# A change to a kernel

A Trainium2 kernel in raw Bass for eight cores. Each change is traced through the code before it is run; then its result is given, and at the end why.

## The inputs

From the reference program:

~~~python
kernel_name = 'mk_hybrid_d1_jaxref_r8_91c56b'
~~~

The reference program's inputs, by name, type and shape, before any split over the cores:

~~~text
L0_attn_a_x: float32 [16, 256, 128]
L0_attn_a_W_attn: float32 [128, 384]
L0_attn_a_W_proj: float32 [128, 128]
L0_attn_b_W_in: float32 [128, 512]
L0_attn_b_conv_w: float32 [4, 1, 256]
L0_attn_b_conv_b: float32 [256]
L0_attn_b_W_x: float32 [256, 96]
L0_attn_b_W_dt: float32 [64, 256]
L0_attn_b_b_dt: float32 [256]
L0_attn_b_A_log: float32 [256, 16]
L0_attn_b_D: float32 [256]
L0_attn_b_W_out: float32 [256, 128]
L0_ffn_w_freq_real: float32 [128, 128]
L0_ffn_w_freq_imag: float32 [128, 128]
L0_ffn_bias: float32 [128]
~~~

## The kernel

This version passes the check below. Parts that the changes do not touch are left out, as marked.

~~~python
from contextlib import ExitStack
import numpy as np
import concourse.bass as bass
from concourse import mybir
F32 = mybir.dt.float32
BF16 = mybir.dt.bfloat16
ALU = mybir.AluOpType
ACT = mybir.ActivationFunctionType
AX = mybir.AxisListType
NCORES = 8
P = 128
B, T, C = 16 // NCORES, 256, 128
TT = T // P
NH, HS, NL = 16, 8, 64
NP = NH // 2
# ... lines 16 to 18 left out
ZC = NL + HS
VC = 2 * HS
DI, DT = 256, 2
NS, RK, KC = 16, 64, 4
NQ = 2
NU = NS // NQ
PARTS = 3
NBC = 2 * PARTS * NS
# ... lines 27 to 29 left out
SPARE = B - 1
POOL_UNITS = (range(NU), range(NU - 1))
WIDE = 7
EPS = 1e-5
# ... lines 34 to 85 left out
TAB, TABW = table_layout(("ident", P), ("eps", 1), ("one", 1), ("qmask", HH), ("kmask", HH),
                         ("part1", 1), ("part2", 1), ("pick", 2 * NS), ("halfsum", P))
DFT, DFTW = table_layout(("cos", C), ("sin", C), ("nsin", C), ("icos", C), ("insin", C))
def shape_tables():
# ... lines 90 to 100 left out
    put("eps", EPS)
    put("one", 1.0)
    r = np.arange(P)[:, None]
    put("part1", -((r % (PARTS * NS) // NS >= 1) & (r < NBC)).astype(np.float32))
    put("part2", -((r % (PARTS * NS) // NS >= 2) & (r < NBC)).astype(np.float32))
    n = np.arange(2 * NS)[None, :]
    put("pick", (r < NBC) & (r // (PARTS * NS) == n // NS) & (r % NS == n % NS))
    angle = 2 * np.pi * (np.outer(p, p) % C) / C
# ... lines 109 to 111 left out
    put_dft("icos", -0.5 * np.cos(angle) / C)
    put_dft("insin", 0.5 * np.sin(angle) / C)
    return tab, dft
def steps_of(engine):
    for word in ORDER[engine].split():
        step, b = word.split("/")
        step, _, n = step.partition(".")
        yield step, int(b), int(n or 0)
class Link:
    def __init__(self, sem):
        self.sem, self.n = sem, 0
    def __call__(self, eng, ins):
        self.n += 1
        ins.then_inc(self.sem, 1)
        eng.wait_ge(self.sem, self.n)
def hybrid_layer_kernel(nc, x, W_attn, W_proj, W_in, conv_w, conv_b, W_x, W_dt, b_dt, A_log, D, W_out,
                        w_re, w_im, bias, tab, dft, out):
    ctx = ExitStack()
    with ctx:
        def sb(name, shape, dt=F32):
            return ctx.enter_context(nc.sbuf_tensor(name, shape, dt))
        def each(name, shape, dt=F32):
            return [sb(f"{name}_{b}", shape, dt) for b in range(B)]
        tb = sb("tb", [P, TABW])
        df = sb("df", [P, DFTW])
        pick_s = sb("pick_s", [P, 2, NS, P], BF16)
        wqkv = sb("wqkv", [P, 3 * C])
        wproj = sb("wproj", [P, C])
        turned = sb("turned", [P, 1 + DT, P])
        wprojT, woutT = turned[:, 0, :], turned[:, 1:1 + DT, :]
        win = sb("win", [P, 2 * DI])
        convw_b = sb("convw_b", [P, KC, P])
        wconv = sb("wconv", [P, KC, P])
        taps = sb("taps", [P, KC])
        convb, nconvb = sb("convb", [P, DT]), sb("nconvb", [P, DT])
        wx = sb("wx", [P, DT, RK + 2 * NS])
        wxT = sb("wxT", [RK, DT, P])
        wbc = sb("wbc", [P, DT, 2, PARTS, NS])
        wdt = sb("wdt", [RK, DI])
        wxdt = sb("wxdt", [P, DT, DI])
        bdt = sb("bdt", [P, DT])
        negA = sb("negA", [P, DT, NS])
        dskip = sb("dskip", [P, DT])
        ddiag = sb("ddiag", [P, DT, P])
        wout = sb("wout", [P, DT, C])
        wre = sb("wre", [P, P])
        wim = sb("wim", [P, P])
        fT = sb("fT", [P, 2, P])
        ffnM = sb("ffnM", [P, C])
        foldedM = sb("foldedM", [P, 1 + DT, C])
        projM, outM = foldedM[:, 0, :], foldedM[:, 1:1 + DT, :]
        bias_b = sb("bias_b", [P, C])
        idle = sb("idle", [P, 512], BF16)
        def const(name):
            return tb[:, TAB[name][0]:TAB[name][1]]
        def wave(name):
            return df[:, DFT[name][0]:DFT[name][1]]
        ident = const("ident")
        SC = DT * NQ * T
        arena = each("arena", [P, 8 * SC])
# ... lines 172 to 175 left out
        EN = [a.rearrange("p (q t) -> p q t", t=T) for a in part(NP * T)]
        ENT = [a.rearrange("p (q t m) -> p q t m", q=NP, t=TT) for a in part(NP * T)]
        ELT = [a.rearrange("p (t q m) -> p t q m", q=NP, t=TT) for a in part(NP * T)]
# ... lines 179 to 184 left out
        work = each("work", [P, 4 * NP * ZC])
        Kw, Yz, Sz, Gz = ([a[:, n * NP * ZC:(n + 1) * NP * ZC].rearrange("p (q c) -> p q c", c=ZC) for a in work]
# ... lines 187 to 189 left out
        xin = sb("xin", [P, B, TT, C])
        xT = each("xT", [P, T])
        a_xn = each("a_xn", [P, TT, C])
        a_xT = each("a_xT", [P, T])
        xpool = each("xpool", [P, NL])
        qkT = each("qkT", [P, 2, T])
        v1 = each("v1", [P, TT, NH, VC])
        wT = each("wT", [P, 2, P])
        qz = each("qz", [P, HH, NL])
        kz = each("kz", [P, HH, NL])
        klu = each("klu", [P, NL])
        nmaxK, sumK, rsumK = each("nmaxK", [P, NP]), each("sumK", [P, NP]), each("rsumK", [P, NP])
        nmaxN, rsumN = each("nmaxN", [P, NP]), each("rsumN", [P, NP])
        den, rden = each("den", [P, NP]), each("rden", [P, NP])
        nmaxL = each("nmaxL", [P, NH])
        zp = each("zp", [P, NP, 2, VC])
# ... lines 206 to 213 stand in the diff
        u, sres = each("u", [P, DT, T]), each("sres", [P, DT, T])
        spe, delta, du = each("spe", [P, DT, T]), each("delta", [P, DT, T]), each("du", [P, DT, T])
        bcf = each("bcf", [NBC, T])
        bch = each("bch", [NBC, T], BF16)
# ... lines 218 to 227 stand in the diff
        def bank(b, k):
            return PS[:, 4 * b + k, :]
        def pairs(b):
            return banks(b, 2, 2).rearrange("p e (q m) -> p (e q) m", m=P)
        def first_column(j):
            return NL if j == NITER - 1 else 0
        def sem(name):
            return ctx.enter_context(nc.semaphore(name))
        once = """xT_ps xT_ready a_xn_ready a_xT_ps a_xT_ready xpool_ready lm_ps qz_ready klu_ready kz_ready
            k_ps k_ready q_ps q_ready v_ps v_ready K_ps K_sub K_exp K_ready cs_ps den_ready nv_ps w_ready Y0_ps
            wT_ps wT_ready zp_ready Ls_ps y_ps yT_ready proj_ps f_ps x1_ready x1b_ready x2_ready
            m_xn_ready m_xT_ps m_xT_ready x2T_ps x2T_ready v1_ps conv1_ready conv_ps ve_ready ve_cut vgate_ready u_ready
            res_ps re_ready re_cut rgate_ready sres_ready dt_ps spe_ready spe_cut sp_ready delta_ready
            bc_ps bc_hi bc_ready dA_zero ym_ready out_ps g_ps x3_ready x3b_ready x4_ready""".split()
        S = {n: sem(n) for n in once}
        var_ready = [sem(f"var_ready{n}") for n in range(4)]
        rs_ready = [sem(f"rs_ready{n}") for n in range(4)]
# ... lines 245 to 252 stand in the diff
        heads_go = sem("heads_go")
        block = ctx.enter_context(nc.Block())
        @block.sync
        def _(sp):
            sp.dma_start(xin[:, :, :, :], x.rearrange("b (t p) c -> p b t c", p=P)).then_inc(I["x_in"], 16)
            sp.dma_start(tb[:, :], tab).then_inc(I["tab_in"], 16)
            sp.dma_start(wqkv[:, :], W_attn).then_inc(I["qkv_in"], 16)
            for dst, src in ((df[:, :], dft), (wre[:, :], w_re), (wim[:, :], w_im), (wproj[:, :], W_proj),
                             (wout[:, :, :], W_out.rearrange("(t p) c -> p t c", p=P)),
                             (bias_b[:, :], bias.rearrange("(a c) -> a c", a=1).broadcast_to([P, C]))):
                sp.dma_start(dst, src).then_inc(I["ffn_in"], 16)
            for dst, src in ((wx[:, :, :], W_x.rearrange("(t p) r -> p t r", p=P)), (wdt[:, :], W_dt),
                             (win[:, :], W_in),
                             (convw_b[:, :, :], conv_w[:, :, 0:P].rearrange("k a d -> a k d").broadcast_to([P, KC, P])),
                             (negA[:, :, :], A_log.rearrange("(t p) n -> p t n", p=P))):
                sp.dma_start(dst, src).then_inc(I["mamba_in"], 16)
            sp.dma_start(taps[:, :], conv_w[:, :, P:DI].rearrange("k a p -> p (k a)"),
                         allow_slow_non_contiguous=True).then_inc(I["mamba_in"], 16)
            for dst, src in ((convb, conv_b), (bdt, b_dt), (dskip, D)):
                sp.dma_start(dst[:, :], src.rearrange("(t p) -> p t", p=P),
                             allow_slow_non_contiguous=True).then_inc(I["mamba_in"], 16)
            for b in range(B):
                sp.wait_ge(S["x4_ready"], b + 1)
                sp.dma_start(out[b].rearrange("(t p) c -> p t c", p=P), x4[b][:, :, :]).then_inc(I["x_out"], 16)
            sp.wait_ge(I["x_out"], 16 * B)
        @block.tensor
        def _(pe):
            def turn(dst, src, done):
                for t in range(TT):
                    mm = pe.transpose(dst[:, t * P:(t + 1) * P], src[:, t, :], ident)
                mm.then_inc(done, 1)
            def project(dst, *terms):
                for t in range(TT):
                    for n, (xT, w) in enumerate(terms):
                        mm = pe.matmul(dst[:, t * C:(t + 1) * C], xT[:, t * P:(t + 1) * P], w,
                                       start=(n == 0), stop=(n == len(terms) - 1))
                return mm
            def keep_busy(dst, n):
                for _ in range(n):
                    pe.matmul(dst[:, :], idle[:, 0:P], idle[:, :], start=True, stop=True)
            def turn_x(b, _):
                turn(bank(b, 3), xin[:, b], S["xT_ps"])
            def turn_xn(b, _):
# ... lines 296 to 298 left out
                for k in range(2):
                    for t in range(TT):
                        mm = pe.transpose(bank(b, k)[:, t * P:(t + 1) * P], a_xn[b][:, t, :], ident)
                mm.then_inc(S["a_xT_ps"], 1)
            def landmarks(b):
                pe.wait_ge(I["qkv_in"], 16)
                pe.wait_ge(S["xpool_ready"], b + 1)
                pe.wait_ge(S["xT_ready"], b + 1)
                for n in range(2):
                    mm = pe.matmul(bank(b, 2 + n)[:, 0:NL], wqkv[:, n * C:(n + 1) * C], xpool[b][:, :],
                                   start=True, stop=True)
                mm.then_inc(S["lm_ps"], 1)
            def k_rows(b):
                pe.wait_ge(S["a_xT_ready"], b + 1)
                pe.matmul(bank(b, 0)[:, 0:T], wqkv[:, C:2 * C], a_xT[b][:, :], start=True, stop=True
                          ).then_inc(S["k_ps"], 1)
            def q_rows(b):
                pe.matmul(bank(b, 1)[:, 0:T], wqkv[:, 0:C], a_xT[b][:, :], start=True, stop=True
                          ).then_inc(S["q_ps"], 1)
            def v_rows(b, _):
                pe.wait_ge(S["k_ready"], b + 1)
                project(bank(b, 0), (a_xT[b], wqkv[:, 2 * C:3 * C])).then_inc(S["v_ps"], 1)
# ... lines 321 to 346 left out
            def turn_N(b, j):
                pe.wait_ge(E["N_exp"][b], j + 1)
                for s in range(2):
                    for i in range(2):
                        for t in range(TT):
# ... lines 352 to 354 left out
            def column_sums(b, _):
                pe.wait_ge(S["K_ready"], b + 1)
                pe.wait_ge(E["NT_out"][b], 1)
                pe.matmul(bank(b, 0), const("halfsum"), Kw[b][:, :, 0:NL], start=True, stop=True
                          ).then_inc(S["cs_ps"], 1)
            def N_values(b, _):
                pe.wait_ge(E["NT_out"][b], 2)
                pe.wait_ge(E["NT_out_v"][b], 2)
                for g in range(2):
                    for t in range(TT):
                        for c in range(4):
                            q = 4 * g + c
                            mm = pe.matmul(bank(b, 1)[32 * c:32 * c + 32, g * P:(g + 1) * P],
                                           v1[b][:, t, 2 * q:2 * q + 2, :], ENT[b][:, q, t, :],
                                           start=(t == 0), stop=(t == TT - 1))
# ... lines 370 to 375 left out
            def by_head(b, lhs, rhs, c0, done):
                order = [(s, 4 * s + p) for p in range(4) for s in range(2)]
                order += [(1 - s, 4 * s + p) for p in range(4) for s in range(2)]
                pe.sem_inc(heads_go, 1)
                for s, q in order:
                    h = slice(s * NL, (s + 1) * NL)
                    mm = pe.matmul(pairs(b)[h, q, c0:ZC], lhs[b][h, q, 0:NL], rhs[b][h, q, c0:ZC],
                                   start=True, stop=True)
                mm.then_inc(done, 1)
            def first_Y(b, _):
                keep_busy(bank(b, 2), IDLE["Y0"][b])
                pe.wait_ge(S["w_ready"], b + 1)
                by_head(b, Kw, Kw, 0, S["Y0_ps"])
            def square(b, j):
                pe.wait_ge(E["Y_ready"][b], j + 1)
                keep_busy(bank(b, 2), IDLE["square"][NITER * b + j])
                by_head(b, Yz, Yz, 0, E["sq_ps"][b])
# ... lines 393 to 399 stand in the diff
                    pe.wait_ge(S["den_ready"], b + 1)
                    pe.wait_ge(S["w_ready"], b + 1)
                    if b == SPARE:
                        pe.wait_ge(I["projM_sb"], 1)
                        pe.wait_ge(I["dt_sb"], 1)
                else:
                    pe.wait_ge(E["LT_out"][b], t)
                pe.sem_inc(heads_go, 1)
                for s in range(2):
# ... lines 409 to 422 left out
            def L_sums(b, _):
                pe.wait_ge(E["LT_out"][b], TT)
# ... lines 425 to 436 left out
            def turn_m(b, _):
                keep_busy(bank(b, 0), IDLE["norm"][b])
                pe.wait_ge(S["m_xn_ready"], b + 1)
                turn(bank(b, 0), m_xn[b], S["m_xT_ps"])
            def conv(b, _):
# ... lines 442 to 444 left out
                if b == 0:
                    pe.wait_ge(I["wconv_ready"], 1)
# ... lines 447 to 459 left out
            def turn_x2(b, _):
                pe.wait_ge(S["x2_ready"], b + 1)
                turn(bank(b, 1), x2[b], S["x2T_ps"])
# ... lines 463 to 478 left out
            def pick(b, k, s):
                for n in range(NQ):
                    mm = pe.matmul(bank(b, 1)[:, n * T:(n + 1) * T], pick_s[:, s, NQ * k + n, :], bcs[b][:, :],
                                   start=True, stop=True)
                return mm
            def pick_b(b, k):
# ... lines 485 to 489 left out
                pick(b, k, 0).then_inc(E["b_ps"][b], 1)
            def pick_c(b, k):
                pe.wait_ge(E["dBu_ready"][b], k + 1)
                pick(b, k, 1).then_inc(E["c_ps"][b], 1)
# ... lines 494 to 516 left out
            def turn_weights(b, _):
                pe.wait_ge(I["ffn_in"], 16 * NFFN)
                pe.wait_ge(I["mamba_in"], 16 * NMAMBA)
# ... lines 520 to 523 left out
                    pe.transpose(bank(SPARE, 1)[:, (1 + d) * P:(2 + d) * P], wout[:, d, :], ident)
                for d in range(DT):
                    pe.transpose(bank(SPARE, 0)[0:RK, (2 + d) * P:(3 + d) * P], wx[:, d, 0:RK], ident)
                re, im = bank(SPARE, 0)[:, 0:P], bank(SPARE, 0)[:, P:2 * P]
                pe.matmul(re, wre[:, :], wave("cos"), start=True, stop=False)
                pe.matmul(re, wim[:, :], wave("sin"), start=False, stop=True)
                pe.matmul(im, wim[:, :], wave("cos"), start=True, stop=False)
                pe.matmul(im, wre[:, :], wave("nsin"), start=False, stop=True).then_inc(I["turned_ps"], 1)
            def fold_back(b, _):
# ... lines 533 to 543 stand in the diff
                for d in range(DT):
                    mm = pe.matmul(bank(SPARE, 0)[:, (1 + d) * P:(2 + d) * P], woutT[:, d, :], ffnM[:, :],
                                   start=True, stop=True)
                mm.then_inc(I["projM_ps"], 1)
            def landmarks_k_q(b, _):
                landmarks(b)
                k_rows(b)
                q_rows(b)
            pe.wait_ge(I["idle_ready"], 1)
            keep_busy(bank(1, 2), IDLE["x"][0])
            pe.wait_ge(I["tab_in"], 16)
            pe.wait_ge(I["x_in"], 16)
# ... lines 556 to 558 left out
                     first_ffn, "norm": turn_m, "conv": conv, "res": residual, "x2T": turn_x2, "delta": delta_rows, "bc":
                     bc_rows, "b": pick_b, "c": pick_c, "sum": sum_states, "out": project_out, "g": second_ffn,
                     "turn_weights": turn_weights, "fold_back": fold_back, "fold_projections": fold_projections}
            for step, b, n in steps_of("PE"):
                steps[step](b, n)
        @block.scalar
        def _(act):
            act.preload_act_table_set("natural_log_exp_and_others")
            def copy(dst, src, scale=1.0):
# ... lines 568 to 583 stand in the diff
            def a_xT_out(b, _):
                act.wait_ge(S["a_xT_ps"], b + 1)
                copy(a_xT[b][:, :], bank(b, 0)[:, 0:T], scale=-0.5).then_inc(S["a_xT_ready"], 1)
            def klu_out(b):
                act.wait_ge(S["lm_ps"], b + 1)
                copy(klu[b][:, :], bank(b, 3)[:, 0:NL], scale=-0.5 / POOLED).then_inc(S["klu_ready"], 1)
            def k_out(b):
                act.wait_ge(S["k_ps"], b + 1)
                copy(qkT[b][:, 1, :], bank(b, 0)[:, 0:T]).then_inc(S["k_ready"], 1)
            def q_out(b, _):
                act.wait_ge(S["q_ps"], b + 1)
                copy(qkT[b][:, 0, :], bank(b, 1)[:, 0:T]).then_inc(S["q_ready"], 1)
# ... lines 596 to 602 stand in the diff
                act.wait_ge(S["K_sub"], b + 1)
                act.activation(Kw[b][:, :, 0:NL], Kw[b][:, :, 0:NL], ACT.Exp).then_inc(S["K_exp"], 1)
            def N_exp(b, j):
                act.wait_ge(E["N_max"][b], j + 1)
                for n in range(4):
                    s, i = n // 2, n % 2
                    ins = act.activation(EN[b][:, 4 * s + 2 * j + i, :], bank(b, 2 * j + s)[:, i * T:(i + 1) * T],
                                         ACT.Exp, bias=nmaxN[b][:, 4 * j + n:4 * j + n + 1])
                ins.then_inc(E["N_exp"][b], 1)
            def NT_out(b, j):
                act.wait_ge(E["NT_ps"][b], j + 1)
                copy(ENT[b][:, 2 * j:2 * j + 2, :, :], bank(b, 2 * j).rearrange("p (i t m) -> p i t m", i=2, t=TT)
                     ).then_inc(E["NT_out"][b], 1)
            def Y_in_G(b, j):
                act.wait_ge(E["Y_ready"][b], j + 1)
                c0 = first_column(j)
                copy(Gz[b][:, :, c0:ZC], Yz[b][:, :, c0:ZC], scale=Y_IN_G).then_inc(E["Yc_ready"][b], 1)
            def L_exp(b, t):
# ... lines 621 to 623 left out
                act.activation(EL[b], EL[b], ACT.Exp).then_inc(E["L_exp"][b], 1)
            def LT_out(b, t):
                act.wait_ge(E["LT_ps"][b], t + 1)
                copy(ELT[b][:, t, :, :].rearrange("p (e q) m -> p e (q m)", e=2), banks(b, 0, 2)
                     ).then_inc(E["LT_out"][b], 1)
            def wT_out(b, _):
                act.wait_ge(S["wT_ps"], b + 1)
                copy(wT[b][:, :, :], bank(b, 1)[:, 0:T].rearrange("p (g m) -> p g m", g=2)).then_inc(S["wT_ready"], 1)
            def m_xT_out(b, _):
                act.wait_ge(S["m_xT_ps"], b + 1)
                copy(xpT[b][:, KC - 1:], bank(b, 0)[:, 0:T], scale=-0.5).then_inc(S["m_xT_ready"], 1)
            def x2T_out(b, _):
                act.wait_ge(S["x2T_ps"], b + 1)
                copy(x2T[b][:, :], bank(b, 1)[:, 0:T]).then_inc(S["x2T_ready"], 1)
            def gate(g, cut, done, b):
                act.wait_ge(S[cut], b + 1)
                act_link(act, act.activation(g[b][:, :, :], g[b][:, :, :], ACT.Ln, bias=const("one")))
                act.activation(g[b][:, :, :], g[b][:, :, :], ACT.Exp, scale=-1.0).then_inc(S[done], 1)
# ... lines 642 to 645 left out
            def v_exp(b, _):
                act.wait_ge(S["conv_ps"], b + 1)
                act.activation(vgate[b][:, 0, :], bank(b, 2)[:, 0:T], ACT.Exp, scale=-1.0, bias=nconvb[:, 0:1])
                act.wait_ge(S["conv1_ready"], b + 1)
                act.activation(vgate[b][:, 1, :], conv1[b][:, :], ACT.Exp, scale=-1.0).then_inc(S["ve_ready"], 1)
            def res_exp(b, _):
                act.wait_ge(S["res_ps"], b + 1)
                act.activation(rgate[b][:, :, :], bank(b, 3).rearrange("p (d t) -> p d t", t=T), ACT.Exp, scale=-1.0
                               ).then_inc(S["re_ready"], 1)
            def sp_exp(b, _):
                act.wait_ge(S["dt_ps"], b + 1)
                for d in range(DT):
                    ins = act.activation(spe[b][:, d, :], bank(b, 0)[:, d * T:(d + 1) * T], ACT.Exp,
                                         bias=bdt[:, d:d + 1])
                ins.then_inc(S["spe_ready"], 1)
            def sp_log(b, _):
                act.wait_ge(S["spe_cut"], b + 1)
                act.activation(spe[b][:, :, :], spe[b][:, :, :], ACT.Ln, bias=const("one")).then_inc(S["sp_ready"], 1)
            def bc_out(b, _):
                act.wait_ge(S["bc_ps"], b + 1)
                copy(bch[b][:, :], bank(b, 1)[0:NBC, 0:T]).then_inc(S["bc_hi"], 1)
            def decay(b, k):
# ... lines 668 to 671 left out
                for d in range(DT):
                    for n in range(NQ):
                        ins = act.activation(dA[b][:, k % 2, d, n, 1:T], delta[b][:, d, 1:T], ACT.Exp,
                                             scale=negA[:, d, NQ * k + n:NQ * k + n + 1])
                ins.then_inc(E["dA_ready"][b], 1)
            def c_out(b, k):
                act.wait_ge(E["c_ps"][b], k + 1)
                if k >= 2:
                    act.wait_ge(E["hc_ready"][b], k - 1)
# ... lines 681 to 691 stand in the diff
                copy(wxT[:, :, :], bank(SPARE, 0)[0:RK, 2 * P:4 * P].rearrange("p (d c) -> p d c", d=DT))
                copy(turned[:, :, :], bank(SPARE, 1)[:, 0:3 * P].rearrange("p (n c) -> p n c", n=3)
                     ).then_inc(I["turned_sb"], 1)
# ... lines 695 to 703 stand in the diff
                copy(foldedM[:, :, :], bank(SPARE, 0)[:, 0:3 * P].rearrange("p (n c) -> p n c", n=3)
                     ).then_inc(I["projM_sb"], 1)
            def landmarks_k(b, _):
                klu_out(b)
                k_out(b)
            act.wait_ge(I["tab_in"], 16)
            steps = {"x": x_out_of_psum, "rstd0": rstd_0, "xn": a_xT_out, "landmarks": landmarks_k, "q": q_out, "v":
                     v_out, "K_exp": K_exp, "N": N_exp, "NT": NT_out, "Yc": Y_in_G, "L_sub": L_exp, "LT":
                     LT_out, "w": wT_out, "proj": rstd_1, "stats": rstd_2, "norm": m_xT_out, "conv": v_exp, "v_gate":
                     v_gate, "res": res_exp, "x2T": x2T_out, "res_gate": res_gate, "delta": sp_exp, "bc": bc_out, "soft":
                     sp_log, "decay": decay, "c": c_out, "out": rstd_3, "turn_weights": turned_out, "fold_back":
                     folded_out, "fold_projections": projections_out}
            for step, b, n in steps_of("ACT"):
# ... lines 717 to 740 stand in the diff
                                   win[:, 0:P].unsqueeze(1).broadcast_to([P, KC, P]), ALU.mult)
                for d in range(DT):
                    for s in range(2):
                        pool.tensor_copy(wbc[:, d, s, :, :], wx[:, d, RK + s * NS:RK + (s + 1) * NS].unsqueeze(1)
                                         .broadcast_to([P, PARTS, NS]))
                pool.tensor_tensor(ddiag[:, :, :], ident.unsqueeze(1).broadcast_to([P, DT, P]),
                                   spread(dskip[:, :], P), ALU.mult).then_inc(I["wconv_ready"], 1)
            def landmark_keys(b, _):
                pool.wait_ge(S["klu_ready"], b + 1)
                pool.tensor_tensor(kz[b][:, :, :], klu[b][:, :].unsqueeze(1).broadcast_to([P, HH, NL]),
                                   spread(const("kmask"), NL), ALU.mult).then_inc(S["kz_ready"], 1)
            def Y_less_S(b, j):
                pool.wait_ge(E["Yc_ready"][b], j + 1)
                pool.wait_ge(E["S_ready"][b], j + 1)
                c0 = first_column(j)
                pool.tensor_tensor(Gz[b][:, :, c0:ZC], Gz[b][:, :, c0:ZC], Sz[b][:, :, c0:ZC], ALU.subtract
                                   ).then_inc(E["G_ready"][b], 1)
            def biased(b, dst, src, ready, done):
                pool.wait_ge(I["ffn_in"], 16 * NFFN)
                pool.wait_ge(S[ready], b + 1)
                pool.tensor_tensor(dst[b][:, :, :], src[b][:, :, :], bias_b[:, :].unsqueeze(1).broadcast_to([P, TT, C]),
                                   ALU.add).then_inc(S[done], 1)
# ... lines 763 to 766 left out
            def times_c(b, k):
# ... lines 768 to 771 left out
                pool.tensor_tensor(hc[b][:, k % 2].rearrange("p d n t -> p d (n t)"),
                                   hst[b][:, k % 2].rearrange("p d n t -> p d (n t)"),
                                   c_sb[b][:, k % 2].rearrange("p n t -> p (n t)").unsqueeze(1)
                                   .broadcast_to([P, DT, NQ * T]), ALU.mult).then_inc(E["hc_ready"][b], 1)
            def biased_1(b, _):
                biased(b, x1b, x1, "x1_ready", "x1b_ready")
            def biased_3(b, _):
                biased(b, x3b, x3, "x3_ready", "x3b_ready")
            pool.wait_ge(I["tab_in"], 16)
# ... lines 781 to 783 left out
                steps[step](b, n)
        @block.vector
        def _(dve):
            def spread(ap, n):
                return ap.unsqueeze(2).broadcast_to([ap.shape[0], ap.shape[1], n])
            def statistics(tiles, s, m, done):
                for t, rows in enumerate(tiles):
                    ins = dve.bn_stats(s[:, t, :], rows)
                dve_link(dve, ins)
# ... lines 793 to 810 stand in the diff
                dve.wait_ge(S["a_xT_ps"], b + 1)
                dve.tensor_reduce(xpool[b][:, :], bank(b, 1)[:, 0:T].rearrange("p (l r) -> p l r", r=POOLED),
                                  AX.X, ALU.add).then_inc(S["xpool_ready"], 1)
            def landmark_queries(b, _):
                dve.wait_ge(S["lm_ps"], b + 1)
                dve.tensor_tensor(qz[b][:, :, :], bank(b, 2)[:, 0:NL].unsqueeze(1).broadcast_to([P, HH, NL]),
                                  spread(const("qmask"), NL), ALU.mult).then_inc(S["qz_ready"], 1)
            def K_less_max(b, _):
                dve.wait_ge(S["K_ps"], b + 1)
                sc = banks(b, 2, 2)[:, :, 0:4 * NL].rearrange("p s (i m) -> p s i m", m=NL)
                mx = nmaxK[b][:, :].rearrange("p (s i) -> p s i", s=2)
                dve_link(dve, dve.tensor_reduce(mx, sc, AX.X, ALU.max, negate=True))
                dve.tensor_tensor(Kw[b][:, :, 0:NL].rearrange("p (s i) m -> p s i m", s=2), sc,
                                  mx.unsqueeze(3).broadcast_to([P, 2, 4, NL]), ALU.add).then_inc(S["K_sub"], 1)
# ... lines 825 to 829 left out
            def NT_out(b, j):
                dve.wait_ge(E["NT_ps"][b], j + 1)
                dve.tensor_copy(ENT[b][:, 4 + 2 * j:6 + 2 * j, :, :],
                                bank(b, 2 * j + 1).rearrange("p (i t m) -> p i t m", i=2, t=TT)
                                ).then_inc(E["NT_out_v"][b], 1)
            def K_softmax(b, _):
                dve.wait_ge(S["K_exp"], b + 1)
                dve_link(dve, dve.tensor_reduce(sumK[b][:, :], Kw[b][:, :, 0:NL], AX.X, ALU.add))
                dve_link(dve, dve.reciprocal(rsumK[b][:, :], sumK[b][:, :]))
                dve.tensor_tensor(Kw[b][:, :, 0:NL], Kw[b][:, :, 0:NL], spread(rsumK[b][:, :], NL), ALU.mult
                                  ).then_inc(S["K_ready"], 1)
            def denominators(b, _):
                dve.wait_ge(S["cs_ps"], b + 1)
                dve_link(dve, dve.tensor_reduce(den[b][:, :], bank(b, 0).rearrange("p (q m) -> p q m", m=NL),
                                                AX.X, ALU.max))
                dve.reciprocal(rden[b][:, :], den[b][:, :]).then_inc(S["den_ready"], 1)
            def N_rows(b, _):
                dve.wait_ge(S["nv_ps"], b + 1)
                nv = bank(b, 1)[:, T:T + NP * 2 * VC].rearrange("p (q c) -> p q c", c=2 * VC)
                for s in range(2):
                    h = slice(s * NL, (s + 1) * NL)
                    ins = dve.reciprocal(rsumN[b][h, :], nv[h, :, s * VC + HS])
                dve_link(dve, ins)
                for s in range(2):
                    h = slice(s * NL, (s + 1) * NL)
                    ins = dve.tensor_tensor(Kw[b][h, :, NL:ZC], nv[h, :, s * VC:s * VC + HS],
                                            spread(rsumN[b][h, :], HS), ALU.mult)
                ins.then_inc(S["w_ready"], 1)
            def first_Y(b, _):
                dve.wait_ge(S["Y0_ps"], b + 1)
                dve.tensor_tensor(Yz[b][:, :, :], pairs(b)[:, :, 0:ZC], spread(rden[b][:, :], ZC), ALU.mult
                                  ).then_inc(E["Y_ready"][b], 1)
            def S_of_square(b, j):
                dve.wait_ge(E["sq_ps"][b], j + 1)
                dve.scalar_tensor_tensor(out=Sz[b][:, :, :], in0=Yz[b][:, :, :], scalar=Y_IN_S,
                                         in1=pairs(b)[:, :, 0:ZC], op0=ALU.mult, op1=ALU.add
                                         ).then_inc(E["S_ready"][b], 1)
            def next_Y(b, j):
                dve.wait_ge(E["cube_ps"][b], j + 1)
                dve.wait_ge(E["G_ready"][b], j + 1)
                if j < NITER - 1:
                    dve.scalar_tensor_tensor(out=Yz[b][:, :, :], in0=pairs(b)[:, :, 0:ZC], scalar=SS_IN_Y,
                                             in1=Gz[b][:, :, :], op0=ALU.mult, op1=ALU.add
                                             ).then_inc(E["Y_ready"][b], 1)
                else:
                    for s in range(2):
                        h = slice(s * NL, (s + 1) * NL)
                        ins = dve.scalar_tensor_tensor(out=zp[b][h, :, 0, s * HS:(s + 1) * HS],
                                                       in0=pairs(b)[h, :, NL:ZC], scalar=SS_IN_Y,
                                                       in1=Gz[b][h, :, NL:ZC], op0=ALU.mult, op1=ALU.add)
                    ins.then_inc(S["zp_ready"], 1)
# ... lines 881 to 885 left out
            def L_less_max(b, t):
# ... lines 887 to 889 left out
                dve.tensor_tensor(EL[b], L_flat(b), spread(nmaxL[b][:, :], NL), ALU.add).then_inc(E["L_sub"][b], 1)
            def L_rows(b, _):
                dve.wait_ge(S["Ls_ps"], b + 1)
                dve_link(dve, dve.reciprocal(rsumL[b][:, :], bank(b, 0)[:, 0:T]))
            def attended(b, _):
                dve.wait_ge(S["y_ps"], b + 1)
                dve.tensor_tensor(yT[b][:, :], bank(b, 1)[:, 0:T], rsumL[b][:, :], ALU.mult).then_inc(S["yT_ready"], 1)
            def add_rows(b, dst, src, k, ready, done):
                dve.wait_ge(S[ready], b + 1)
                dve.tensor_tensor(dst[b][:, :, :], src, bank(b, k)[:, 0:T].rearrange("p (t c) -> p t c", c=C), ALU.add
# ... lines 900 to 911 stand in the diff
                add_rows(b, x1, xin[:, b], 2, "proj_ps", "x1_ready")
                stats_of(1, b, x1)
            def first_ffn(b, _):
                ffn(1, b, x2, x1b, 3, ("f_ps", "x1b_ready"), "x2_ready")
            def mamba_stats(b, _):
# ... lines 917 to 923 stand in the diff
                dve.tensor_scalar(g[b][:, :, :], g[b][:, :, :], LN_MOST, None, ALU.min).then_inc(S[done], 1)
            def convolve(b, _):
                dve.wait_ge(I["mamba_in"], 16 * NMAMBA)
                dve.wait_ge(S["v1_ps"], b + 1)
                dve_link(dve, dve.tensor_scalar(conv1[b][:, :], bank(b, 0)[:, 0:T], taps[:, 0:1], convb[:, 1:2],
                                                ALU.mult, ALU.add))
                for k in range(1, KC):
                    ins = dve.scalar_tensor_tensor(out=conv1[b][:, :], in0=bank(b, 0)[:, k:k + T],
                                                   scalar=taps[:, k:k + 1], in1=conv1[b][:, :],
                                                   op0=ALU.mult, op1=ALU.add)
                    if k < KC - 1:
                        dve_link(dve, ins)
                ins.then_inc(S["conv1_ready"], 1)
# ... lines 937 to 940 left out
            def silu_v(b, _):
                dve.wait_ge(S["vgate_ready"], b + 1)
                dve.scalar_tensor_tensor(out=u[b][:, 0, :], in0=bank(b, 2)[:, 0:T], scalar=convb[:, 0:1],
                                         in1=vgate[b][:, 0, :], op0=ALU.add, op1=ALU.mult)
                dve.tensor_tensor(u[b][:, 1, :], conv1[b][:, :], vgate[b][:, 1, :], ALU.mult).then_inc(S["u_ready"], 1)
            def silu_res(b, _):
                dve.wait_ge(S["rgate_ready"], b + 1)
                dve.tensor_tensor(sres[b][:, :, :], bank(b, 3).rearrange("p (d t) -> p d t", t=T), rgate[b][:, :, :],
                                  ALU.mult).then_inc(S["sres_ready"], 1)
            def cut_delta(b, _):
                cut(b, spe, "spe_ready", "spe_cut")
            def split_bc(b, _):
                dve.wait_ge(S["bc_hi"], b + 1)
                dve_link(dve, dve.scalar_tensor_tensor(out=bcf[b][:, :], in0=bch[b][:, :],
                                                       scalar=const("part1")[0:NBC, :], in1=bank(b, 1)[0:NBC, 0:T],
                                                       op0=ALU.mult, op1=ALU.add))
                dve_link(dve, dve.tensor_copy(bch[b][:, :], bcf[b][:, :]))
                dve.scalar_tensor_tensor(out=bcs[b][0:NBC, :], in0=bch[b][:, :], scalar=const("part2")[0:NBC, :],
                                         in1=bcf[b][:, :], op0=ALU.mult, op1=ALU.add).then_inc(S["bc_ready"], 1)
            def softplus(b, _):
                dve.wait_ge(S["sp_ready"], b + 1)
                for d in range(DT):
                    ins = dve.scalar_tensor_tensor(out=delta[b][:, d, :], in0=bank(b, 0)[:, d * T:(d + 1) * T],
                                                   scalar=bdt[:, d:d + 1], in1=spe[b][:, d, :],
                                                   op0=ALU.add, op1=ALU.max)
                ins.then_inc(S["delta_ready"], 1)
                dve.wait_ge(S["delta_ready"], b + 1)
                dve_link(dve, dve.tensor_tensor(du[b][:, :, :], delta[b][:, :, :], u[b][:, :, :], ALU.mult))
            def driven(b):
                return banks(b, 2, 2).rearrange("p d (n t) -> p d n t", t=T)
            def drive(b, k):
# ... lines 972 to 976 left out
                dve.tensor_tensor(driven(b), bank(b, 1).rearrange("p (n t) -> p n t", t=T).unsqueeze(1)
                                  .broadcast_to([P, DT, NQ, T]),
                                  du[b][:, :, :].unsqueeze(2).broadcast_to([P, DT, NQ, T]), ALU.mult
                                  ).then_inc(E["dBu_ready"][b], 1)
            def scan(b, k):
# ... lines 982 to 989 left out
                dve.tensor_tensor_scan(flat(hst[b][:, k % 2]), flat(dA[b][:, k % 2]), flat(driven(b)), 0.0,
                                       ALU.mult, ALU.add
                                       ).then_inc(E["h_ready"][b], 1)
            def last_times_c(b, k):
# ... lines 994 to 996 left out
                dve.tensor_tensor(hc[b][:, k % 2].rearrange("p d n t -> p d (n t)"),
                                  hst[b][:, k % 2].rearrange("p d n t -> p d (n t)"),
                                  bank(b, 1).unsqueeze(1).broadcast_to([P, DT, NQ * T]), ALU.mult
                                  ).then_inc(E["last_hc"][b], 1)
            def gated(b, _):
                dve.wait_ge(E["sum_ps"][b], NU)
                dve.wait_ge(S["sres_ready"], b + 1)
                dve.tensor_tensor(ym[b][:, :, :], bank(b, 0).rearrange("p (d t) -> p d t", t=T), sres[b][:, :, :],
                                  ALU.mult).then_inc(S["ym_ready"], 1)
            def second_ffn_stats(b, _):
                add_rows(b, x3, x2[b][:, :, :], 1, "out_ps", "x3_ready")
                stats_of(3, b, x3)
            def second_ffn(b, _):
                ffn(3, b, x4, x3b, 2, ("g_ps", "x3b_ready"), "x4_ready")
            def first_norm(b, _):
                normalise(a_xn[b], xin[:, b], mv0, rs0, b * TT, S["a_xn_ready"])
# ... lines 1013 to 1019 stand in the diff
                     "cube": next_Y, "L": L_max, "L_sub": L_less_max, "L_sums": L_rows, "L_values": attended, "proj": first_ffn_stats, "ffn1": first_ffn, "stats": mamba_stats, "norm": mamba_norm,
                     "conv": convolve, "cut_v": cut_v, "u": silu_v, "cut_res": cut_res, "sres": silu_res, "delta":
                     cut_delta, "bc": split_bc, "soft": softplus, "drive": drive, "scan": scan, "hc": last_times_c,
                     "gated": gated, "out": second_ffn_stats, "ffn2": second_ffn}
            for step, b, n in steps_of("DVE"):
                steps[step](b, n)
_INS = ['L0_attn_a_x', 'L0_attn_a_W_attn', 'L0_attn_a_W_proj', 'L0_attn_b_W_in', 'L0_attn_b_conv_w',
        'L0_attn_b_conv_b', 'L0_attn_b_W_x', 'L0_attn_b_W_dt', 'L0_attn_b_b_dt', 'L0_attn_b_A_log',
        'L0_attn_b_D', 'L0_attn_b_W_out', 'L0_ffn_w_freq_real', 'L0_ffn_w_freq_imag', 'L0_ffn_bias']
def kernel(**inputs):
# ... lines 1030 to 1038 left out
    for name, a in arrays.items():
        shards = _np.split(a, NCORES) if name == "L0_attn_a_x" else [a] * NCORES
        for core, shard in zip(cores, shards):
            core[f"in_{name}"] = shard
        args.append(nc.dram_tensor(f"in_{name}", shards[0].shape, _mybir.dt.from_np(a.dtype), kind="ExternalInput").ap())
    args.append(nc.dram_tensor("out_x", (B, T, C), F32, kind="ExternalOutput").ap())
# ... lines 1045 to 1047 left out
~~~

## The check

Each version is built for the chip and then run in the instruction-level simulator with its race detector on. The run must end, and the outputs must be finite and agree with the reference within bounds. A version can fail by a data race, a semaphore race, a deadlock, NaN or inf, wrong values, a read of memory that it has not written, or a refusal by the build. The simulator fills memory that was never written with NaN and refuses most reads of bytes that still belong to an earlier tile. The race detector takes semaphore waits and drains, with what follows from them, as order. Queue order serves between TensorE's matmuls and transposes, except in the row-tile case below; on another engine it does not order a compute instruction's write after an earlier compute instruction's read, whatever the distance. It also counts as data races, when nothing orders them, two engines on one PSUM bank and 32-partition quadrant, reads included; two matmuls from different row tiles of one tiling mode into one bank and quadrant; and two Pool instructions in which different Q7 cores both read or both write the same 16 partitions, the cores being counted from each operand's start partition. A wait on an engine's compute instruction covers its earlier compute instructions. Most reads of SBUF or PSUM bytes last written under another tensor's name are refused, padding included.

## Change 1, to the kernel above

~~~diff
--- before.py
+++ after.py
@@ -206,8 +206,8 @@
         heads_one = sb("heads_one", [P, 3, VC])
         rsumL = each("rsumL", [P, T])
         yT = each("yT", [P, T])
-        x1, x1b, x2, x3, x3b, x4 = (each(n, [P, TT, C]) for n in ("x1", "x1b", "x2", "x3", "x3b", "x4"))
-        m_xn = each("m_xn", [P, TT, C])
+        x1, x1b, x2, m_xn = (each(n, [P, TT, C]) for n in ("x1", "x1b", "x2", "m_xn"))
+        x3, x3b, x4 = x1, x1b, m_xn
         x2T = each("x2T", [P, T])
         xpT = each("xpT", [P, KC - 1 + T])
         conv1 = each("conv1", [P, T])
@@ -218,10 +218,12 @@
         bcs = each("bcs", [P, T], BF16)
         c_sb = each("c_sb", [P, 2, NQ, T])
         ym = each("ym", [P, DT, T])
-        st0, mv0, rs0 = sb("st0", [P, B * TT, 6]), sb("mv0", [P, B * TT, 2]), sb("rs0", [P, 4, B * TT])
+        st0, mv0 = sb("st0", [P, B * TT, 6]), sb("mv0", [P, B * TT, 2])
+        newton0, rs0 = sb("newton0", [P, B * TT, 9]), sb("rs0", [P, B * TT, 4])
         st = [None] + [each(f"st{n}", [P, TT, 6]) for n in (1, 2, 3)]
         mv = [None] + [each(f"mv{n}", [P, TT, 2]) for n in (1, 2, 3)]
-        rs = [None] + [each(f"rs{n}", [P, 4, TT]) for n in (1, 2, 3)]
+        newton = [None] + [each(f"newton{n}", [P, TT, 9]) for n in (1, 2, 3)]
+        rs = [None] + [each(f"rs{n}", [P, TT, 4]) for n in (1, 2, 3)]
         PS = ctx.enter_context(nc.psum_tensor("PS", [P, 8, 512], F32))
         def banks(b, first, n=1):
             return PS[:, 4 * b + first:4 * b + first + n, :]
@@ -245,8 +247,8 @@
         often = """N_ps N_max N_exp NT_ps NT_out NT_out_v Y_ready Yc_ready sq_ps S_ready G_ready cube_ps L_ps L_max L_sub L_exp
             LT_ps LT_out c_ps b_ps c_ready dA_ready dBu_ready h_ready hc_ready last_hc sum_ps""".split()
         E = {n: [sem(f"{n}{b}") for b in range(B)] for n in often}
-        setup = """x_in tab_in qkv_in ffn_in mamba_in x_out pick_ready filled zeros_ready wconv_ready idle_ready
-            turned_ps turned_sb M_ps M_sb projM_ps projM_sb dt_folded dt_sb expA negA_ready""".split()
+        setup = """x_in tab_in qkv_in ffn_in mamba_in x_out newton_ready zeros_ready wconv_ready idle_ready
+            turned_ps turned_sb folds_ps M_sb projM_ps projM_sb dt_sb""".split()
         I = {n: sem(n) for n in setup}
         NFFN, NMAMBA = 6, 9
         dve_link, act_link = Link(sem("dve_link")), Link(sem("act_link"))
@@ -393,7 +395,7 @@
             def cube(b, j):
                 pe.wait_ge(E["S_ready"][b], j + 1)
                 keep_busy(bank(b, 2), IDLE["cube"][NITER * b + j])
-                by_head(b, Sz, Sz, first_column(j), E["cube_ps"][b])
+                by_head(b, Sz, Sz, 0, E["cube_ps"][b])
             def L_scores(b, t):
                 if t == 0:
                     pe.wait_ge(S["kz_ready"], b + 1)
@@ -533,11 +535,11 @@
                 pe.wait_ge(I["turned_sb"], 1)
                 pe.matmul(bank(SPARE, 0)[:, 0:P], fT[:, 0, :], wave("icos"), start=True, stop=False)
                 pe.matmul(bank(SPARE, 0)[:, 0:P], fT[:, 1, :], wave("insin"), start=False, stop=True
-                          ).then_inc(I["M_ps"], 1)
+                          ).then_inc(I["folds_ps"], 1)
                 for d in range(DT):
                     mm = pe.matmul(bank(SPARE, 1)[:, d * DI:(d + 1) * DI], wxT[:, d, :], wdt[:, :],
                                    start=True, stop=True)
-                mm.then_inc(I["dt_folded"], 1)
+                mm.then_inc(I["folds_ps"], 1)
             def fold_projections(b, _):
                 pe.wait_ge(I["M_sb"], 1)
                 pe.matmul(bank(SPARE, 0)[:, 0:P], wprojT, ffnM[:, :], start=True, stop=True)
@@ -568,16 +570,19 @@
                 return act.activation(dst, src, ACT.Copy, scale=scale)
             def first_rstd(n, b, r, var):
                 act.wait_ge(var_ready[n], b + 1)
-                act_link(act, act.activation(r[:, 0, :], var, ACT.Ln, bias=const("eps")))
-                act.activation(r[:, 1, :], r[:, 0, :], ACT.Exp, scale=-0.5).then_inc(rs_ready[n], 1)
+                if n == 0:
+                    act.wait_ge(I["newton_ready"], 2)
+                act_link(act, act.activation(r[:, :, 8], var, ACT.Ln, bias=const("eps")))
+                act.activation(r[:, :, 2:5], r[:, :, 8:9].broadcast_to([P, r.shape[1], 3]), ACT.Exp, scale=-0.5
+                               ).then_inc(rs_ready[n], 1)
             def rstd_0(b, _):
-                first_rstd(0, 0, rs0, mv0[:, :, 1])
+                first_rstd(0, 0, newton0, mv0[:, :, 1])
             def rstd_1(b, _):
-                first_rstd(1, b, rs[1][b], mv[1][b][:, :, 1])
+                first_rstd(1, b, newton[1][b], mv[1][b][:, :, 1])
             def rstd_2(b, _):
-                first_rstd(2, b, rs[2][b], mv[2][b][:, :, 1])
+                first_rstd(2, b, newton[2][b], mv[2][b][:, :, 1])
             def rstd_3(b, _):
-                first_rstd(3, b, rs[3][b], mv[3][b][:, :, 1])
+                first_rstd(3, b, newton[3][b], mv[3][b][:, :, 1])
             def x_out_of_psum(b, _):
                 act.wait_ge(S["xT_ps"], b + 1)
                 copy(xT[b][:, :], bank(b, 3)[:, 0:T]).then_inc(S["xT_ready"], 1)
@@ -596,7 +601,7 @@
             def v_out(b, _):
                 act.wait_ge(S["v_ps"], b + 1)
                 if b == 0:
-                    act.wait_ge(I["zeros_ready"], 1)
+                    act.wait_ge(I["zeros_ready"], 2)
                 copy(v1[b][:, :, :, 0:HS].rearrange("p t h d -> p (t h) d"),
                      bank(b, 0)[:, 0:T].rearrange("p (t d) -> p t d", d=HS)).then_inc(S["v_ready"], 1)
             def K_exp(b, _):
@@ -681,11 +686,9 @@
                 copy(c_sb[b][:, k % 2, :, :], bank(b, 1).rearrange("p (n t) -> p n t", t=T)
                      ).then_inc(E["c_ready"][b], 1)
             def mamba_weights():
-                act.activation(negA[:, :, :], negA[:, :, :], ACT.Exp).then_inc(I["expA"], 1)
-                act.wait_ge(I["expA"], 1)
+                act_link(act, act.activation(negA[:, :, :], negA[:, :, :], ACT.Exp))
                 copy(negA[:, :, :], negA[:, :, :], scale=-1.0)
-                copy(nconvb[:, :], convb[:, :], scale=-1.0).then_inc(I["negA_ready"], 1)
-                act.wait_ge(I["negA_ready"], 1)
+                act_link(act, copy(nconvb[:, :], convb[:, :], scale=-1.0))
             def turned_out(b, _):
                 act.wait_ge(I["turned_ps"], 1)
                 copy(fT[:, :, :], bank(SPARE, 0)[:, 0:2 * P].rearrange("p (n c) -> p n c", n=2))
@@ -695,9 +698,9 @@
                 act.wait_ge(I["mamba_in"], 16 * NMAMBA)
                 mamba_weights()
             def folded_out(b, _):
-                act.wait_ge(I["M_ps"], 1)
+                act.wait_ge(I["folds_ps"], 1)
                 copy(ffnM[:, :], bank(SPARE, 0)[:, 0:P]).then_inc(I["M_sb"], 1)
-                act.wait_ge(I["dt_folded"], 1)
+                act.wait_ge(I["folds_ps"], 2)
                 copy(wxdt[:, :, :], bank(SPARE, 1).rearrange("p (d e) -> p d e", d=DT)).then_inc(I["dt_sb"], 1)
             def projections_out(b, _):
                 act.wait_ge(I["projM_ps"], 1)
@@ -717,24 +720,31 @@
                 steps[step](b, n)
         @block.gpsimd
         def _(pool):
+            chains = [newton0] + [c for n in newton[1:] for c in n]
+            for c in chains:
+                ins = pool.memset(c[:, :, :], 0.0)
+            ins.then_inc(I["newton_ready"], 1)
+            pool.wait_ge(I["newton_ready"], 1)
+            for c in chains:
+                ins = pool.memset(c[:, :, 6:7], -3.0)
+            ins.then_inc(I["newton_ready"], 1)
             for b in range(B):
                 pool.memset(v1[b][:, :, :, :], 1.0)
                 pool.memset(zp[b][:, :, :, :], 0.0)
                 pool.memset(xpT[b][:, :], 0.0)
                 ins = pool.memset(bcs[b][:, :], 0.0)
             ins = pool.memset(heads_one[:, :, :], 0.0)
-            ins.then_inc(I["filled"], 1)
-            pool.wait_ge(I["filled"], 1)
+            ins.then_inc(I["zeros_ready"], 1)
+            pool.wait_ge(I["zeros_ready"], 1)
             pool.memset(heads_one[0:NL, 0:3:2, 0:HS], YS)
             ins = pool.memset(heads_one[NL:P, 0:3:2, HS:VC], YS)
             ins.then_inc(I["zeros_ready"], 1)
-            pool.wait_ge(I["zeros_ready"], 1)
+            pool.wait_ge(I["zeros_ready"], 2)
             def spread(ap, n):
                 return ap.unsqueeze(2).broadcast_to([ap.shape[0], ap.shape[1], n])
             def pickers(b, _):
                 for s in range(2):
-                    ins = pool.tensor_copy(pick_s[:, s, :, :], spread(const("pick")[:, s * NS:(s + 1) * NS], P))
-                ins.then_inc(I["pick_ready"], 1)
+                    pool.tensor_copy(pick_s[:, s, :, :], spread(const("pick")[:, s * NS:(s + 1) * NS], P))
             def mamba_weights(b, _):
                 pool.wait_ge(I["mamba_in"], 16 * NMAMBA)
                 pool.tensor_tensor(wconv[:, :, :], convw_b[:, :, :],
@@ -793,18 +803,19 @@
                 for t in range(len(tiles)):
                     ins = dve.bn_aggr(m[:, t, :], s[:, t, :])
                 ins.then_inc(done, 1)
-            def refine(n, b, r, var):
+            def refine(n, b, r, c, var):
+                dve.wait_ge(var_ready[n], b + 1)
+                ins = dve.tensor_scalar(c[:, :, 1], var, EPS, None, ALU.add)
                 dve.wait_ge(rs_ready[n], b + 1)
-                dve_link(dve, dve.scalar_tensor_tensor(out=r[:, 2, :], in0=var, scalar=EPS, in1=r[:, 1, :],
-                                                       op0=ALU.add, op1=ALU.mult))
-                dve_link(dve, dve.tensor_tensor(r[:, 0, :], r[:, 2, :], r[:, 1, :], ALU.mult))
-                dve_link(dve, dve.scalar_tensor_tensor(out=r[:, 3, :], in0=r[:, 0, :], scalar=3.0, in1=r[:, 1, :],
-                                                       op0=ALU.subtract, op1=ALU.mult))
+                dve_link(dve, ins)
+                for t in range(c.shape[1]):
+                    ins = dve.tensor_tensor_scan(r[:, t, :], c[:, t, 0:4], c[:, t, 4:8], 0.0, ALU.mult, ALU.add)
+                dve_link(dve, ins)
             def stats_of(n, b, src):
                 statistics([src[b][:, t, :] for t in range(TT)], st[n][b], mv[n][b], var_ready[n])
             def normalise(dst, src, m, r, t0, done):
                 for t in range(TT):
-                    ins = dve.tensor_scalar(dst[:, t, :], src[:, t, :], m[:, t0 + t, 0:1], r[:, 3, t0 + t:t0 + t + 1],
+                    ins = dve.tensor_scalar(dst[:, t, :], src[:, t, :], m[:, t0 + t, 0:1], r[:, t0 + t, 3:4],
                                             ALU.subtract, ALU.mult)
                 ins.then_inc(done, 1)
             def pool_rows(b, _):
@@ -900,12 +911,12 @@
                                   ).then_inc(S[done], 1)
                 dve.wait_ge(S[done], b + 1)
             def ffn(n, b, dst, src, k, ps, done):
-                refine(n, b, rs[n][b], mv[n][b][:, :, 1])
+                refine(n, b, rs[n][b], newton[n][b], mv[n][b][:, :, 1])
                 for r in ps:
                     dve.wait_ge(S[r], b + 1)
                 for t in range(TT):
                     ins = dve.scalar_tensor_tensor(out=dst[b][:, t, :], in0=bank(b, k)[:, t * C:(t + 1) * C],
-                                                   scalar=rs[n][b][:, 3, t:t + 1], in1=src[b][:, t, :],
+                                                   scalar=rs[n][b][:, t, 3:4], in1=src[b][:, t, :],
                                                    op0=ALU.mult, op1=ALU.add)
                 ins.then_inc(S[done], 1)
             def first_ffn_stats(b, _):
@@ -917,7 +928,7 @@
                 dve.wait_ge(S["x2_ready"], b + 1)
                 stats_of(2, b, x2)
             def mamba_norm(b, _):
-                refine(2, b, rs[2][b], mv[2][b][:, :, 1])
+                refine(2, b, rs[2][b], newton[2][b], mv[2][b][:, :, 1])
                 normalise(m_xn[b], x2[b], mv[2][b], rs[2][b], 0, S["m_xn_ready"])
             def cut(b, g, ready, done):
                 dve.wait_ge(S[ready], b + 1)
@@ -1013,7 +1024,7 @@
             dve.memset(idle[:, :], 0.0).then_inc(I["idle_ready"], 1)
             dve.wait_ge(I["x_in"], 16)
             statistics([xin[:, b, t, :] for b in range(B) for t in range(TT)], st0, mv0, var_ready[0])
-            refine(0, 0, rs0, mv0[:, :, 1])
+            refine(0, 0, rs0, newton0, mv0[:, :, 1])
             dve.wait_ge(I["tab_in"], 16)
             steps = {"xn": first_norm, "pool": pool_rows, "landmarks": landmark_queries, "K": K_less_max, "N": N_max,
                      "K_sum": K_softmax, "NT": NT_out, "sums": denominators, "w": N_rows, "Y0": first_Y, "S": S_of_square,
~~~

### Trace

1. The diff, hunk by hunk:
 - `x3, x3b, x4 = x1, x1b, m_xn` puts three results into older `[P, TT, C]` buffers.
 - `newton0` and `newton[n]`, `[P, *, 9]`, are new; `rs` becomes `[P, *, 4]`.
 - Setup semaphores: `newton_ready` and `folds_ps` are added; `pick_ready`, `filled`, `M_ps`, `dt_folded`, `expA` and `negA_ready` go.
 - `cube` always starts at column 0.
 - Both PE folds increment `folds_ps`, and ACT waits for 1, then 2.
 - `first_rstd` writes columns 8 and 2:5 of a chain, with a wait on `newton_ready` for n = 0.
 - `v_out` waits for `zeros_ready` 2.
 - ACT `mamba_weights` uses `act_link`.
 - Pool clears the chains and sets column 6; `filled` is merged into `zeros_ready`.
 - `refine` writes column 1, then scans; `normalise` and `ffn` index `[.., 3]`.

2. Aliased x1 and x3. x1[b] is written by DVE and read by DVE `bn_stats` and by Pool `biased_1`. Can the x3 write overtake the Pool read? DVE `first_ffn` waits for `x1b_ready`, which the Pool add increments, and `second_ffn_stats` follows x2 in the data flow. The `bn_stats` reads are followed by `dve_link(dve, ins)`, a wait that covers them. This pair is ordered.

3. Aliased x1b and x3b. DVE reads x1b in `ffn(1, ...)`, and Pool writes x3b after `x3_ready`. That increment comes from a later DVE add, so a wait on it covers the earlier read. Aliased m_xn and x4: PE transposes m_xn before `m_xT_ps`, and DVE writes x4 after `g_ps`, a later PE increment. PE completes matmuls in program order. Output DMA reads x4 only after `x4_ready`. Closed.

4. Newton arithmetic. Memset gives zeros and then `c[:, :, 6:7]` = -3. With v = var + EPS in column 1 and r in columns 2, 3 and 4, the scan operands are data0 = [0, v, r, r] and data1 = [r, 0, -3, 0].
 - Element 0: 0·0 + r = r.
 - Element 1: v·r + 0.
 - Element 2: r·(v·r) - 3.
 - Element 3: r·(v·r² - 3) + 0.
 The old code gave `(r[2]*r[1] - 3) * r[1]`, the same value, -2 times the refined root, which the -0.5 scales undo. `r[:, t, 3:4]` picks element 3. Shapes: columns 0:4 and 4:8 are each `[P, 4]`, like the output. Both inputs lie in one SBUF tensor starting at partition 0, so the quadrant rule is satisfied.

5. ACT's side of the chain. `act_link` separates the Ln write of column 8 from the Exp read. For n = 0 there is `act.wait_ge(I["newton_ready"], 2)`. Pool increments once after the first loop of memsets and once after the second, and a wait covers the engine's earlier instructions, so both loops are finished before ACT writes. For n = 1..3 the wait is already behind ACT, since DVE cannot produce `var_ready[1]` before `rs_ready[0]` is met. Pool's own overwrite of column 6 is guarded by `pool.wait_ge(I["newton_ready"], 1)`.

6. DVE's side of the chain. The new lines are `dve.wait_ge(var_ready[n], b + 1)`, then `ins = dve.tensor_scalar(c[:, :, 1], var, EPS, None, ALU.add)`, and only afterwards `dve.wait_ge(rs_ready[n], b + 1)`. Does anything order this write after Pool's `pool.memset(c[:, :, :], 0.0)`, which also writes column 1?
 - For n = 0 the DVE queue holds, from its start: `dve.memset(idle...)`, `dve.wait_ge(I["x_in"], 16)`, `statistics(...)` with one `dve_link`, then `refine(0, 0, rs0, newton0, mv0[:, :, 1])`.
 - `x_in` comes from an SP DMA that waits on nothing from Pool. `dve_link` and `var_ready[0]` are DVE's own.
 - The `newton_ready` wait sits on ACT. It reaches DVE only through `rs_ready[0]`, which is waited for after the `tensor_scalar` has been issued.
 - In the other direction Pool waits for nothing of DVE's before its memsets.
 So `newton0[:, :, 1]`, 4 elements per partition (B*TT = 4), has two writers on two engines without an order. If the memset landed last, v would be 0 and the root 1.5 times wrong; the usual timing would probably have Pool first.

7. The same write for n = 1, 2 and 3. DVE has passed `rs_ready[0]` by then, whose ACT increment followed `newton_ready` ≥ 2. All chains are cleared before that, so these writes are ordered. The fault is confined to `newton0`. The scan's reads of `newton0` follow both `rs_ready[0]` and `dve_link`.

8. `cube` with column 0. `S_of_square` writes all of `Sz[b][:, :, :]`, so the matmul reads written bytes. The last `next_Y` still reads only `NL:ZC` of PSUM and Gz. The extra columns are finite and unused.

9. `folds_ps`. PE increments after the M fold and again after the dt fold. The first wait for 1 can be met only by the earlier one because PE completes in order. ffnM and wxdt are copied behind values 1 and 2. No ambiguity.

10. `zeros_ready`: Pool increments to 1, waits, writes the YS blocks, increments to 2 and waits for 2; `v_out` asks for 2. ACT `mamba_weights`: the Exp is linked before the negating copy, and the last link covers both copies. `pick_ready` has no printed waiter; `wconv_ready` on the same Pool queue could cover the pick copies, but the deciding order is left out.

11. Weighing. The aliases, scan arithmetic and merged semaphores hold in the printed lines. The fault met first is the n = 0 write of column 1 against Pool's clearing memset, with no order on any schedule. A detector that works from waits should report it at the kernel's start, ahead of any value comparison. The forecast is a data race on `newton0`.

Verdict before the run: it fails with a data race (chance of passing: 4 in 100).

### Result

The version failed with a data race.

~~~text
RaceCondition: Single-core race (core 0)
WRITE(newton0) without proper synchronization with prior op WRITE(newton0) which is Pool instruction #5, but this WRITE is only synchronized with Pool instructions through #4.
Prior Instruction I-1424 :  PL Memset out=[dt.float32@newton0_set:[[36, 128], [1, 36]]] mode=Const constant=0 
Current Instruction I-1588 : DVE TensorScalarPtr wait:S[var_ready0]>=1 out=[dt.float32@newton0_set+1:[[36, 128], [9, 4]]] in=[dt.float32@mv0_set+1:[[8, 128], [2, 4]], 0.00001] op0=AluOpType.add reverse0=False op1=AluOpType.bypass reverse1=False apply_transpose=False is_tensor_scalar_addr=False is_scalar_tensor_tensor=False is_tensor_tensor_scan=False negate_second_output=False  update:S[dve_link]++1
~~~

## Trying a fix

Step 6 found this fault. Instruction I-1588 is the `tensor_scalar` writing column 1 (offset +1, stride 9, 4 elements) of `newton0`; I-1424, Pool instruction #5, is the clearing memset. Its only wait, `var_ready0`, follows DVE's own work. DVE must wait for `newton_ready` first.

~~~diff
--- before.py
+++ after.py
@@ -1025,4 +1025,5 @@
             dve.wait_ge(I["x_in"], 16)
             statistics([xin[:, b, t, :] for b in range(B) for t in range(TT)], st0, mv0, var_ready[0])
+            dve.wait_ge(I["newton_ready"], 2)
             refine(0, 0, rs0, newton0, mv0[:, :, 1])
             dve.wait_ge(I["tab_in"], 16)
~~~

Value 2 of `newton_ready` follows both Pool loops, so the column 1 write comes after every clearing memset, and later chains inherit that order. Pool reaches 2 without waiting for DVE, so no deadlock arises, and no increment is added. The remaining risk is a fault this early stop hid: an alias, the dropped `pick_ready`, or the left-out step order. The printed lines support each of them, so passing is likely. Chance of passing: 88 in 100.

The patched version passed the check.

The run confirms that the wait before `refine(0, 0, rs0, newton0, mv0[:, :, 1])` ends the race; the patched version was not run on a chip. It cures the fault and keeps the whole change. A wait for 1 would already follow the clear; 2 also holds DVE behind the column 6 loop. Inside `refine`, under `n == 0` and ahead of the `tensor_scalar`, it would serve too. "The printed lines support each of them" is false of `pick_ready` and the step order, which rest on left-out lines, and of the aliases as far as they lean on that order.

## Why change 1 failed

The rule comes from the check: only semaphore waits and drains, with what follows from them, order two engines, and a wait issued after a write cannot protect that write.

Before the change no such pair existed: `refine` wrote only `r`, which Pool never touched.

A chip can be harmed: the Trainium skill's architecture overview says that engines run in parallel unless a semaphore stands between them. A late clear gives v = 0 and a scan result of -3r instead of about -2r. That order was not run.

The trace in hindsight. The forecast of a data race on `newton0` was right, and step 6 decided it. Step 6's "the usual timing would probably have Pool first" is a guess that no run on a chip shows. Steps 2 and 3 lean on the left-out `ORDER` for the sequence of steps, and step 10 leaves the `pick_s` copies open because the deciding order is left out. The patched version keeps the aliases, the scan, the wider `cube`, `folds_ps` and the absence of `pick_ready`, so the check accepts them together; that settles nothing about the chip.

To carry over. When a buffer that one engine initialises gains a write to the same bytes from a second engine, check that a wait which follows the initialiser, directly or through another engine, stands before that write. A wait that stands only before a third engine's write, or is issued after the write, does not serve.
